# A change to a kernel

A Trainium2 kernel in raw Bass. Each change is traced through the code before it is run; then its result is given, and at the end why.

## The inputs

From the reference program:

~~~python
kernel_name = 'mk_flamingo_gated_d2_seqx_r8_9c915e'
~~~

The reference program's inputs, by name, type and shape:

~~~text
x: float32 [16, 64, 512]
ctx_4096: float32 [16, 64, 512]
mask_BxSxS2_ff1: float32 [16, 64, 64]
g_xattn: float32 [2]
g_ffn: float32 [2]
L0_xattn_Wq: float32 [64, 64]
L0_xattn_bq: float32 [64]
L0_xattn_Wk: float32 [64, 64]
L0_xattn_bk: float32 [64]
L0_xattn_Wv: float32 [64, 64]
L0_xattn_bv: float32 [64]
L0_xattn_Wo: float32 [64, 64]
L0_xattn_bo: float32 [64]
L0_ffn_gate: float32 [8, 16]
L0_ffn_kernel: float32 [512, 512]
L0_ffn_bias: float32 [512]
L0_ffn_lora_A: float32 [16, 32, 512]
L0_ffn_lora_B: float32 [16, 512, 32]
L0_ffn_lora_A_shared: float32 [32, 512]
L0_ffn_lora_B_shared: float32 [512, 32]
L1_xattn_wq: float32 [512, 4096]
L1_xattn_wk: float32 [512, 1024]
L1_xattn_wv: float32 [512, 1024]
L1_xattn_wo: float32 [4096, 512]
L1_ffn_router_w: float32 [4, 512]
L1_ffn_A: float32 [4, 16, 512]
L1_ffn_B: float32 [4, 512, 16]
~~~

## The kernel

This version passes the check below. Parts that the changes do not touch are left out, as marked.

~~~python
from contextlib import ExitStack
import numpy as np
import concourse.bass as bass
from concourse import mybir
F32 = mybir.dt.float32
F32R = mybir.dt.float32r
ALU = mybir.AluOpType
ACT = mybir.ActivationFunctionType
AX_X = mybir.AxisListType.X
P = 128
BATCH, SEQ, D = 16, 64, 512
PAIRS = BATCH * SEQ // P
# ... lines 13 to 24 stand in the diff
HALF = P // RANK
GROUPS, GH, DK = 8, 4, 128
MASKED = -1e9
HUGE = 3e38
EXPERTS, ERANK = 4, 16
MID = EXPERTS * ERANK
LORA_SCALE = 4.0
ds = bass.ds
def after(eng, sem, value):
    if not isinstance(value, int) or value > 0:
        eng.wait_ge(sem, value)
def three_passes(pe, out, weights, moving, k_steps, part=None):
    last = None
    for k in part or range(k_steps):
        wh, wl = weights(k)
        mh, ml = moving(k)
        for n, (w, m) in enumerate(((wl, mh), (wh, ml), (wh, mh))):
            last = pe.matmul(out, w, m, start=(k == 0 and n == 0), stop=(k == k_steps - 1 and n == 2))
    return last
class Pool:
    def __init__(self, nc, ctx, stage):
        self.nc, self.ctx, self.stage = nc, ctx, stage
    def sb(self, name, shape, dt=F32):
        return self.ctx.enter_context(self.nc.sbuf_tensor(f"{self.stage}_{name}", shape, dt))
    def ps(self, name, shape):
        return self.ctx.enter_context(self.nc.psum_tensor(f"{self.stage}_{name}", shape, F32))
    def sem(self, name):
        return self.ctx.enter_context(self.nc.semaphore(f"{self.stage}_{name}"))
class RowNorm:
# ... lines 54 to 59 left out
    def moments_of(self, dve, src, turn):
# ... lines 61 to 68 left out
        dve.tensor_scalar(self.moments[:, 1:2], self.moments[:, 1:2], EPS, None, ALU.add).then_inc(self.steps, 1)
# ... lines 70 to 72 left out
    def root(self, pool, turn):
        pool.wait_ge(self.steps, self.STEPS * turn + 5)
        pool.tensor_tensor(self.rstd[:], self.moments[:, 1:2], self.power[:], ALU.pow).then_inc(self.rooted, 1)
    def apply(self, dve, out, src, turn):
        dve.wait_ge(self.rooted, turn + 2)
        dve.tensor_scalar(out, src, self.moments[:, 0:1], self.rstd[:], ALU.subtract, ALU.mult)\
           .then_inc(self.applied, 1)
def tile_of(x, t):
    return x[:, ds(t, 1), :].rearrange("p o d -> p (o d)")
def layer_0_attention(nc, a, x_all, ident, gates, k_dram, v_dram, ffn):
    with ExitStack() as ctx:
        al = Pool(nc, ctx, "a")
        ctx_t = al.sb("ctx_t", [P, 2, D])
        big = ffn.lora[:].rearrange("p (k h) n -> p k (h n)", k=KT)
        ctxTh = al.sb("ctxTh", [P, KT, PAIRS * P], F32R)
        ctxTl = al.sb("ctxTl", [P, KT, PAIRS * P], F32R)
        wvh = al.sb("wvh", [P, KT, GROUPS * DK], F32R)
# ... lines 90 to 134 stand in the diff
                eng.tensor_tensor(ctxTl[:, k], big[:, k], ctxTh[:, k].bitcast(F32), ALU.subtract).then_inc(done, 1)
        wk_view = a["wk"].rearrange("(k p) n -> p k n", p=P)
        x_view = a["x"].rearrange("(t p) d -> p t d", p=P)
        ctx_view = a["ctx"].rearrange("(t p) d -> p t d", p=P)
        block = ctx.enter_context(nc.Block())
        @block.sync
        def _(sp):
            def load_wk(g):
                after(sp, s["wlo"], g)
                sp.dma_start(land[:], wk_view[:, :, ds(g * DK, DK)]).then_inc(s["wk_in"], 16)
            def load_ctx(p):
                if not isinstance(p, int) or p >= 2:
                    sp.wait_ge(s["l0v"], p - 1)
# ... lines 148 to 150 left out
            def store(g):
# ... lines 152 to 154 left out
                sp.wait_ge(s["v1_ev"], g + 1)
                sp.dma_start(v_dram[:, :, ds(g, 1), :].rearrange("g p o n -> p g (o n)"),
                             vrow[:].rearrange("p h n -> p (h n)").rearrange("p (g n) -> p g n", n=DK))\
                  .then_inc(s["v_st"], 16)
            sp.dma_start(x_all[:, 0], x_view[:, 0]).then_inc(s["x0_in"], 16)
# ... lines 160 to 163 left out
            sp.dma_start(x_all[:, 1], x_view[:, 1]).then_inc(s["x1_in"], 16)
            for k in range(KT):
                sp.wait_ge(s["ctx_lo_a" if k < KT // 2 else "ctx_lo_b"], k % (KT // 2) + 1)
                sp.dma_start(big[:, k], a["wv"][k * P:k * P + P, :]).then_inc(wv_in[k], 16)
            sp.dma_start(x_all[:, 2:], x_view[:, 2:]).then_inc(s["x_in"], 16)
# ... lines 169 to 171 left out
            sp.wait_ge(s["wv_lo"], KT)
            ffn.load(sp, a)
# ... lines 174 to 179 left out
            sp.wait_ge(s["k_st"], 16 * GROUPS)
            sp.wait_ge(s["v_st"], 16 * GROUPS)
        @block.scalar
        def _(act):
            act.wait_ge(s["zeroed"], 1)
# ... lines 185 to 191 stand in the diff
            def split_wk(g):
                act.wait_ge(s["wk_in"], 16 * g + 16)
                after(act, s["k1"], g)
                act.activation(wh[:], land[:], ACT.Copy).then_inc(s["whi"], 1)
            def take_tile(p):
                after(act, s["v1"], p)
# ... lines 198 to 256 stand in the diff
            act.wait_ge(s["ctx_lo_a"], KT // 2)
            act.wait_ge(s["ctx_lo_b"], KT // 2)
            take_tile(0)
            act.wait_ge(s["tab_in"], TABLES)
            act.activation(gates[:], gates[:], ACT.Tanh).then_inc(s["gate"], 1)
# ... lines 262 to 268 stand in the diff
            body(0, before=False)
# ... lines 270 to 280 stand in the diff
            pool.memset(kpad[:], 0.0).then_inc(s["zeroed"], 1)
# ... lines 282 to 287 stand in the diff
                pool.tensor_tensor(wl[:], land[:], wh[:].bitcast(F32), ALU.subtract).then_inc(s["wlo"], 1)
            def rotate_k(p, h):
                if isinstance(p, int) and p == 0 and h == 0:
                    pool.wait_ge(s["tab_in"], TABLES)
                pool.wait_ge(s["ksw"], 4 * p + 2 * h + 2)
                kv = ksw[:, h].rearrange("p (b q) -> p b q", q=SEQ)
                pool.tensor_tensor(kv, kv, sink[:].rearrange("p (o q) -> p o q", o=1)
                                   .broadcast_to([P, D // SEQ, SEQ]), ALU.mult).then_inc(s["kt2"], 1)
                pool.wait_ge(s["kt2"], 2 * p + h + 1)
                pool.wait_ge(s["kcos"], 2 * p + h + 1)
                pool.tensor_tensor(krot[:, h], krot[:, h], ksw[:, h], ALU.add).then_inc(s["kready"], 1)
            def x_update(p):
# ... lines 300 to 325 stand in the diff
            body(0, before=False)
            with pool.Fori(1, PAIRS - 1) as p:
                body(p)
            body(PAIRS - 1, more=False)
            x_update(PAIRS - 1)
        @block.vector
        def _(dve):
            def k_cos(p, h):
# ... lines 334 to 503 stand in the diff
        self.lora = al.sb("lora", [P, 2 * LORA_CHUNKS, D])
        self.lora_a, self.lora_b = self.lora[:, 0:LORA_CHUNKS], self.lora[:, LORA_CHUNKS:]
        self.a_all = al.sb("a_all", [P, KT, PAIRS, 2 * RANK])
        self.gcol = al.sb("gcol", [P, LORA_CHUNKS, PAIRS])
# ... lines 508 to 511 left out
    def mix_gates(self, dve):
        dve.wait_ge(self.loaded, 16 * self.LOADS)
        for c in range(LORA_CHUNKS):
            dve.tensor_tensor(self.mix[:, c], self.gcol[:, c].rearrange("p (b o) -> p b o", o=1)
                              .broadcast_to([P, PAIRS, RANK]),
                              self.eye_r[:].rearrange("p (o r) -> p o r", o=1).broadcast_to([P, PAIRS, RANK]),
                              ALU.mult).then_inc(self.mixed, 1)
    def effective_a(self, pe, bank, k):
        if k == 0:
            pe.wait_ge(self.mixed, LORA_CHUNKS)
        after(pe, self.a_ev, max(k - 1, 0))
        for c in range(LORA_CHUNKS):
            last = pe.matmul(bank, self.lora_a[:, c, k * P:k * P + P], self.mix[:, c].rearrange("p b r -> p (b r)"),
                             start=(c == 0), stop=(c == LORA_CHUNKS - 1))
        last.then_inc(self.a, 1)
# ... lines 527 to 537 left out
def layer_0_ffn(nc, a, x_all, ident, gates, xTh, xTl, ffn, att):
    with ExitStack() as ctx:
        al = Pool(nc, ctx, "f")
# ... lines 541 to 544 left out
        xn, xn2 = al.sb("xn", [P, D]), al.sb("xn2", [P, D])
# ... lines 546 to 620 left out
        def _(dve):
# ... lines 622 to 634 left out
            def low(p):
                dve.wait_ge(s["hi"], p + 1)
                cols = ds(p * P, P)
# ... lines 638 to 653 left out
        def _(pe):
            def effective_b(h):
                for c in range(LORA_CHUNKS):
                    last = pe.matmul(out_ps[:, h], mix[:, c, h * HALF:h * HALF + HALF].rearrange("p b r -> p (b r)"),
                                     lora_b[:, c], start=(c == 0), stop=(c == LORA_CHUNKS - 1))
                last.then_inc(s["eff"], 1)
            def transpose(p):
                pe.wait_ge(norm1.applied, p + 1)
                after(pe, s["t1_ev"], p)
                for k in range(KT):
                    last = pe.transpose(t1_ps[:, k], xn[:, k * P:k * P + P], ident[:])
                last.then_inc(s["t1"], 1)
# ... lines 666 to 728 left out
        self.xn = al.sb("xn", [P, 2, D])
        self.xnT = al.sb("xnT", [P, 2, KT, P])
        self.mid = al.sb("mid", [P, PAIRS, MID + EXPERTS])
        self.norm = RowNorm(al, "norm")
# ... lines 733 to 736 left out
        for half in (slice(0, MID), slice(MID, 2 * MID)):
# ... lines 738 to 748 left out
    def apply(self, dve, x_all, t):
        after(dve, self.t, t - 1)
        self.norm.apply(dve, self.xn[:, t % 2], x_all[:, t], t)
    def transpose(self, pe, ident, t_ps, t):
        if 0 <= t < PAIRS:
            pe.wait_ge(self.norm.applied, t + 1)
            after(pe, self.t_ev, t)
            for k in range(KT):
                last = pe.transpose(t_ps[:, k], self.xn[:, t % 2, k * P:k * P + P], ident[:])
            last.then_inc(self.t, 1)
# ... lines 759 to 782 left out
        self.kT = al.sb("kT", [P, PAIRS * P])
        self.vr = al.sb("vr", [P, PAIRS, DK])
        self.s = {n: al.sem(n) for n in ("tab_in", "mask_in", "wq_in", "wo_in", "k_in", "v_in", "wq_hi", "wq_lo", "q")}
# ... lines 786 to 810 left out
        h, half = i % GH, i // GH
# ... lines 812 to 818 left out
    def wq_low(self, pool, g, part=None):
# ... lines 820 to 823 left out
def layer_1_attention(nc, a, x_all, gates, ident, xTh, xTl, att, experts):
    with ExitStack() as ctx:
        al = Pool(nc, ctx, "g")
        cosq, sinq, cap, wqh, wql = att.cosq, att.sinq, att.cap, att.wqh, att.wql
        wo_land, kT, vr = att.wo_land, att.kT, att.vr
        woh, wol = al.sb("woh", [P, GH, D], F32R), al.sb("wol", [P, GH, D], F32R)
        qT = al.sb("qT", [P, BATCH, GH, SEQ])
        qcos, qsw = al.sb("qcos", [P, 2, D]), al.sb("qsw", [P, 2, D])
        S = al.sb("S", [P, PAIRS, 2, P])
        smax, ssum, srec = (al.sb(n, [P, PAIRS, 4]) for n in ("smax", "ssum", "srec"))
        PT = al.sb("PT", [P, PAIRS, 2 * P])
        oh, ol = al.sb("oh", [P, 2, GH, 2, SEQ], F32R), al.sb("ol", [P, 2, GH, 2, SEQ], F32R)
        a_ps = att.a_ps
        s_ps = [al.ps("s_ps0", [P, D]), al.ps("s_ps1", [P, D])]
        o_ps = [al.ps(f"o_ps{b}", [P, GH, SEQ]) for b in range(2)]
# ... lines 839 to 852 left out
        def bank(kind, i, first=False):
# ... lines 854 to 889 left out
            def exp(g, c):
                act.wait_ge(s["sub"], CH * g + c + 1)
                t = S[:, 2 * c:2 * c + 2]
                act.activation(t, t, ACT.Exp).then_inc(s["expd"], 1)
# ... lines 894 to 991 left out
        def _(dve):
# ... lines 993 to 1006 left out
            def rotate(g, i):
# ... lines 1008 to 1012 left out
                h, half = i % GH, i // GH
                dve.tensor_tensor(qT[:, half * 8:half * 8 + 8, h, :], qcos[:, i % 2].rearrange(per_seq, q=SEQ),
                                  qsw[:, i % 2].rearrange(per_seq, q=SEQ), ALU.add).then_inc(s["qrot"], 1)
            def rows(t, c):
                return t[:, 2 * c:2 * c + 2].rearrange("p t n -> p (t n)").rearrange("p (n o) -> p n o", o=1)\
                    .broadcast_to([P, 8, SEQ])
            def chunk(c):
                return S[:, 2 * c:2 * c + 2].rearrange("p t h n -> p (t h n)").rearrange("p (n k) -> p n k", k=SEQ)
            def stat(t, c):
                return t[:, 2 * c:2 * c + 2].rearrange("p t n -> p (t n)")
            def group(g, q=True):
                def limit(c):
                    dve.wait_ge(s["score"], CH * g + c + 1)
                    for t in range(2):
                        last = dve.tensor_tensor(
# ... lines 1028 to 1031 left out
                def less_max(c):
                    dve.wait_ge(s["cap"], CH * g + c + 1)
                    dve.tensor_reduce(stat(smax, c), chunk(c), AX_X, ALU.max).then_inc(s["mx"], 1)
                    dve.wait_ge(s["mx"], CH * g + c + 1)
                    dve.tensor_tensor(chunk(c), chunk(c), rows(smax, c), ALU.subtract).then_inc(s["sub"], 1)
                def normalise(c):
                    dve.wait_ge(s["expd"], CH * g + c + 1)
                    dve.tensor_reduce(stat(ssum, c), chunk(c), AX_X, ALU.add).then_inc(s["ssum"], 1)
                    dve.wait_ge(s["ssum"], CH * g + c + 1)
                    dve.reciprocal(stat(srec, c), stat(ssum, c)).then_inc(s["srec"], 1)
                    dve.wait_ge(s["srec"], CH * g + c + 1)
                    dve.tensor_tensor(chunk(c), chunk(c), rows(srec, c), ALU.mult).then_inc(s["norm"], 1)
# ... lines 1044 to 1048 left out
                def add(g, t):
# ... lines 1050 to 1114 left out
        def _(pe):
# ... lines 1116 to 1129 left out
            def project_q(g, i, first=False):
                if i == 0:
                    pe.wait_ge(s["wq_lo"], KT * g + KT)
                if not first:
                    wait_bank(g - 1, "q", i)
                elif i >= 2:
                    pe.wait_ge(s["qcos"], i - 1)
                att.q_tile(pe, bank("q", i, first)[:], i, xTh, xTl)
            def group(g, q=True):
                pe.wait_ge(s["k_in"], 16 * g + 16)
                for c in range(CH):
                    if c % 2 == 0:
                        pe.wait_ge(s["qrot"], QT * g + GH * (1 + c // 2))
                    if c < 2:
                        after(pe, s["pt"], PAIRS * g)
                    else:
                        pe.wait_ge(s["cap"], CH * g + c - 1)
                    for t in range(2):
                        for h in range(2):
# ... lines 1149 to 1157 stand in the diff
                    after(pe, s["olo"], 2 * (PAIRS * g + t))
                    for b in range(2):
                        r = slice(b * SEQ, b * SEQ + SEQ)
                        last = pe.matmul(o_ps[b][:].rearrange("p h q -> p (h q)"), vr[r, t, :], PT[r, t, :],
                                         start=True, stop=True)
                    last.then_inc(s["av"], 1)
                parts = (wqh, wql) if not q else (woh, wol)
                def project_out(g, t, kind="out", parts=(woh, wol)):
# ... lines 1166 to 1172 left out
                def transpose(t):
                    pe.wait_ge(s["norm"], CH * g + t // 2 + 1)
                    if t >= 2:
                        pe.wait_ge(s["pt"], PAIRS * g + t - 1)
                    for h in range(2):
                        last = pe.transpose(s_ps[t % 2][:, h * P:h * P + P], S[:, t, h], ident[:])
                    last.then_inc(s["t"], 1)
# ... lines 1180 to 1213 left out
def layer_1_ffn(nc, a, x_all, ident, gates, experts, out):
    with ExitStack() as ctx:
        al = Pool(nc, ctx, "h")
# ... lines 1217 to 1249 left out
        def _(dve):
# ... lines 1251 to 1281 left out
            def low(t):
                dve.wait_ge(s["m_hi"], t + 1)
                rows = parts[MID:, t % 2]
# ... lines 1285 to 1312 left out
def flamingo_gated(nc, a, out):
    k_dram = nc.dram_tensor("k_scratch", (GROUPS, P, PAIRS * P), F32, kind="Internal").ap()
    v_dram = nc.dram_tensor("v_scratch", (GROUPS, P, PAIRS, DK), F32, kind="Internal").ap()
    with ExitStack() as ctx:
        al = Pool(nc, ctx, "all")
        x_all = al.sb("x_all", [P, PAIRS, D])
        ident = al.sb("ident", [P, P])
        gates = al.sb("gates", [P, 4])
        ffn = FfnInputs(Pool(nc, ctx, "ffn"))
        layer_0_attention(nc, a, x_all, ident, gates, k_dram, v_dram, ffn)
        al = Pool(nc, ctx, "att")
        xTh = al.sb("xTh", [P, KT, PAIRS * P], F32R)
        xTl = al.sb("xTl", [P, KT, PAIRS * P], F32R)
        att = AttentionInputs(al, k_dram, v_dram)
        layer_0_ffn(nc, a, x_all, ident, gates, xTh, xTl, ffn, att)
        experts = Experts(Pool(nc, ctx, "exp"))
        layer_1_attention(nc, a, x_all, gates, ident, xTh, xTl, att, experts)
        layer_1_ffn(nc, a, x_all, ident, gates, experts, out)
def rotary_tables(scale):
    freq = 1.0 / np.float32(10000.0) ** (np.arange(0, DK, 2, dtype=np.float32) / np.float32(DK))
    angle = (np.arange(SEQ, dtype=np.float32)[:, None] * freq[None, :]).T.astype(np.float64)
    cos, sin = np.cos(angle) * scale, np.sin(angle) * scale
# ... lines 1335 to 1344 stand in the diff
    lower = np.arange(EXPERTS)[None, :] < np.arange(EXPERTS)[:, None]
    c["first"] = np.tile(lower.astype(np.float32).reshape(1, -1), (P, 1))
    return c
def kernel(**inputs):
    import concourse.bacc as bacc
    from concourse.bass_utils import run_bass_kernel_spmd
    i = {k: np.asarray(v) for k, v in inputs.items()}
    rows = BATCH * SEQ
    arrays = {
        "x": i["x"].reshape(rows, D),
        "ctx": i["ctx_4096"].reshape(rows, D),
# ... lines 1356 to 1380 left out
~~~

## The check

Each version is built for the chip and then run in the instruction-level simulator with its race detector on. The run must end, and the outputs must be finite and agree with the reference within bounds. A version can fail by a data race, a semaphore race, a deadlock, NaN or inf, wrong values, a read of memory that it has not written, or a refusal by the build. The simulator fills memory that was never written with NaN and refuses most reads of bytes that still belong to an earlier tile. The race detector takes semaphore waits and drains, with what follows from them, as order. Queue order serves between TensorE's matmuls and transposes, except in the row-tile case below; on another engine it does not order a compute instruction's write after an earlier compute instruction's read, whatever the distance. It also counts as data races, when nothing orders them, two engines on one PSUM bank and 32-partition quadrant, reads included; two matmuls from different row tiles of one tiling mode into one bank and quadrant; and two Pool instructions in which different Q7 cores both read or both write the same 16 partitions, the cores being counted from each operand's start partition. A wait on an engine's compute instruction covers its earlier compute instructions. Most reads of SBUF or PSUM bytes last written under another tensor's name are refused, padding included.

## Change 1, to the kernel above

~~~diff
--- before.py
+++ after.py
@@ -13,12 +13,15 @@
 KT = D // P
 EPS = 1e-5
 WIN, PAD, HD0 = 16, 8, 8
-ROWS0 = P // HD0
-PADDED = PAD + D + WIN - PAD - 1
-STRIP = 2 * ROWS0
+STRIP = 32
 STRIPS = P // STRIP
-BURSTS = WIN // STRIPS
-TAP_ORDER = [8 * half + 2 * strip + odd for half in range(2) for odd in range(2) for strip in range(STRIPS)]
+QUAD = STRIP // HD0
+STRETCH = 32
+STRETCHES = D // STRETCH
+PER_HALF = STRETCHES // 2
+SPAN = STRETCH + WIN - 1
+PITCH = 64
+PADDED = D - STRETCH + PITCH
 LORAS, RANK = 16, 32
 LORA_CHUNKS = LORAS * RANK // P
 INNER = 2 * RANK + 1
@@ -90,45 +93,42 @@
         wvl = al.sb("wvl", [P, KT, GROUPS * DK], F32R)
         w_diag = al.sb("w_diag", [P, 4, P])
         bias = al.sb("bias", [P, 4])
-        pick = al.sb("pick", [P, 2, STRIP])
+        head, qbias = al.sb("head", [P, QUAD]), al.sb("qbias", [P, QUAD])
+        band = al.sb("band", [P, SPAN])
         cosk, sink = al.sb("cosk", [P, SEQ]), al.sb("sink", [P, SEQ])
         gbo = al.sb("gbo", [P, 1])
         xn = al.sb("xn", [P, D])
         norm = RowNorm(al, "norm")
+        qx = al.sb("qx", [P, STRETCHES, QUAD, STRETCH])
         kpad, vpad = al.sb("kpad", [P, PADDED]), al.sb("vpad", [P, PADDED])
-        prod = al.sb("prod", [P, 2 * STRIPS, D])
-        sT = al.sb("sT", [P, 2, D])
-        probs = al.sb("probs", [P, 4, WIN, ROWS0])
-        smax, ssum, srec = (al.sb(n, [P, 4, ROWS0]) for n in ("smax", "ssum", "srec"))
-        rep = al.sb("rep", [P, 4, 4, P])
-        ev = al.sb("ev", [P, 4, D])
-        evs = al.sb("evs", [P, 4, D])
-        evq = al.sb("evq", [P, 2, D])
+        S = al.sb("S", [P, 2, STRIPS, PER_HALF, PITCH])
+        smax, ssum, srec = (al.sb(n, [P, STRIPS * PER_HALF]) for n in ("smax", "ssum", "srec"))
+        PT = al.sb("PT", [P, PER_HALF // 2, STRIPS, P])
+        vT = al.sb("vT", [P, 2, PER_HALF // 2, P])
+        att = al.sb("att", [P, 2, 2, PER_HALF // 2, STRETCH])
         otmp = al.sb("otmp", [P, D])
         land = al.sb("land", [P, KT, DK])
         wh, wl = al.sb("wh", [P, KT, DK], F32R), al.sb("wl", [P, KT, DK], F32R)
         tokh, tokl = al.sb("tokh", [P, KT, P], F32R), al.sb("tokl", [P, KT, P], F32R)
         ksw, krot = al.sb("ksw", [P, 2, D]), al.sb("krot", [P, 2, D])
         vrow = al.sb("vrow", [P, 2, D])
-        q_ps, k_ps = al.ps("q_ps", [P, D]), al.ps("k_ps", [P, D])
-        s_ps = al.ps("s_ps", [P, 2, D])
-        e_ps = [al.ps("e_ps0", [P, D]), al.ps("e_ps1", [P, D])]
-        e_ps = [s_ps[:, 0], s_ps[:, 1], e_ps[0][:], e_ps[1][:]]
+        s_ps = al.ps("s_ps", [P, STRIPS, D])
+        o_ps = al.ps("o_ps", [P, 2, D])
         kv_ps = [al.ps("kv_ps0", [P, D]), al.ps("kv_ps1", [P, D])]
         eff_ps = [bank[:, 0:PAIRS * RANK] for bank in kv_ps]
-        po = k_ps
+        q_ps, k_ps, v_ps = o_ps[:, 1], o_ps[:, 0], o_ps[:, 0]
         s = {n: al.sem(n) for n in (
             "x0_in", "x1_in", "x_in", "ctx_in", "small_in", "wk_in", "zeroed", "tab_in", "gate", "ctx_hi", "ctx_lo_a", "ctx_lo_b",
-            "wv_hi", "wv_lo",
-            "l0q", "l0k", "l0v", "k_ev", "v_ev", "prod", "score", "sT_ev", "sc", "mx", "sub", "expd",
-            "ssum", "srec", "norm", "rep", "e", "ev", "pair", "quad", "pick_in", "osum", "o_ev", "x_add",
+            "wv_hi", "wv_lo", "mask_in", "qbias",
+            "l0q", "l0k", "l0v", "q_ev", "k_ev", "v_ev", "score", "limited", "mx", "sub", "expd",
+            "ssum", "srec", "norm", "pt", "pt_ev", "vt", "vt_ev", "pv", "part", "att", "osum", "o_ev", "x_add",
             "whi", "wlo", "tok", "k0", "k1", "v0", "v1", "ksw", "kcos", "kt2", "kready", "v0_ev", "v1_ev",
             "k_st", "v_st")}
         ctxT_in = [al.sem(f"ctxT_in{k}") for k in range(KT)]
         wv_in = [al.sem(f"wv_in{k}") for k in range(KT)]
         SMALL = 16 * 4
         TABLES = 16 * 4
-        QUADS = WIN // 4
+        BANKS = PER_HALF // 2
         def ctx_low(eng, chunks, done):
             for k in chunks:
                 eng.wait_ge(s["ctx_hi"], k + 1)
@@ -185,7 +185,8 @@
             for h in (0, 64):
                 act.dma_start(w_diag[h:h + 64, :, h:h + 64], a["W4"].rearrange("c (n o) -> c n o", n=4)).then_inc(s["small_in"], 16)
                 act.dma_start(bias[h:h + 64, :], a["b4"]).then_inc(s["small_in"], 16)
-            act.dma_start(pick[:].rearrange("p o c -> p (o c)"), a["pick"]).then_inc(s["pick_in"], 16)
+            act.dma_start(head[:], a["head"]).then_inc(s["mask_in"], 16)
+            act.dma_start(band[:], a["band"]).then_inc(s["mask_in"], 16)
             for tensor, view in ((ident[:], a["ident"]), (cosk[:], a["cosk"]), (sink[:], a["sink"]),
                                  (gates[:], a["g4"].partition_broadcast(P))):
                 act.dma_start(tensor, view).then_inc(s["tab_in"], 16)
@@ -198,59 +199,78 @@
                 cols = ds(p * P, P)
                 act.activation(tokh[:], ctxTh[:, :, cols].bitcast(F32), ACT.Copy)
                 act.activation(tokl[:], ctxTl[:, :, cols].bitcast(F32), ACT.Copy).then_inc(s["tok"], 1)
+            def q_evacuate(p):
+                act.wait_ge(s["l0q"], p + 1)
+                for h in range(QUAD):
+                    last = act.activation(qx[:, :, h], q_ps.rearrange("p (i t) -> p i t", t=STRETCH), ACT.Identity,
+                                          bias=qbias[:, h:h + 1], scale=head[:, h:h + 1])
+                last.then_inc(s["q_ev"], 1)
             def k_evacuate(p):
                 act.wait_ge(s["l0k"], p + 1)
-                after(act, s["prod"], WIN * p)
-                act.activation(kpad[:, PAD:PAD + D], k_ps[:], ACT.Identity, bias=bias[:, 1:2]).then_inc(s["k_ev"], 1)
-            def out_evacuate(p):
-                act.wait_ge(s["osum"], QUADS * p + QUADS)
+                act.activation(kpad[:, PAD:PAD + D], k_ps, ACT.Identity, bias=bias[:, 1:2]).then_inc(s["k_ev"], 1)
+            def v_evacuate(p):
+                act.wait_ge(s["l0v"], p + 1)
+                after(act, s["vt"], 2 * p)
+                act.activation(vpad[:, PAD:PAD + D], v_ps, ACT.Identity, bias=bias[:, 2:3]).then_inc(s["v_ev"], 1)
+            def out_evacuate(p, bank):
+                act.wait_ge(s["osum"], p + 1)
                 after(act, s["x_add"], p)
-                act.activation(otmp[:], po[:], ACT.Identity, bias=gbo[:], scale=gates[:, 0:1]).then_inc(s["o_ev"], 1)
+                act.activation(otmp[:], bank, ACT.Identity, bias=gbo[:], scale=gates[:, 0:1]).then_inc(s["o_ev"], 1)
+            def exp(p, h):
+                act.wait_ge(s["sub"], 2 * p + h + 1)
+                taps = S[:, h, :, :, 0:SPAN].rearrange("p g i k -> p (g i) k")
+                act.activation(taps, taps, ACT.Exp, scale=float(HD0) ** -0.5).then_inc(s["expd"], 1)
+            def keep_turned(p, h):
+                for b in range(BANKS):
+                    act.wait_ge(s["pt"], BANKS * (2 * p + h) + b + 1)
+                    act.activation(PT[:, b].rearrange("p g n -> p (g n)"), s_ps[:, b], ACT.Copy).then_inc(s["pt_ev"], 1)
+            def keep_values(p, h):
+                act.wait_ge(s["vt"], 2 * p + h + 1)
+                act.activation(vT[:, h].rearrange("p i n -> p (i n)"), o_ps[:, 1], ACT.Copy).then_inc(s["vt_ev"], 1)
             def swap_k(p, h):
                 act.wait_ge(s["kcos"], 2 * p + h + 1)
                 after(act, s["kready"], 2 * p)
-                act.activation(ksw[0:64, h], kv_ps[1 - h][64:128, :], ACT.Copy).then_inc(s["ksw"], 1)
-                act.activation(ksw[64:128, h], kv_ps[1 - h][0:64, :], ACT.Copy).then_inc(s["ksw"], 1)
-            def v_evacuate(p):
-                act.wait_ge(s["l0v"], p + 1)
-                after(act, s["ev"], WIN * p)
-                act.activation(vpad[:, PAD:PAD + D], kv_ps[0][:], ACT.Identity, bias=bias[:, 2:3]).then_inc(s["v_ev"], 1)
+                act.activation(ksw[0:64, h], kv_ps[h][64:128, :], ACT.Copy).then_inc(s["ksw"], 1)
+                act.activation(ksw[64:128, h], kv_ps[h][0:64, :], ACT.Copy).then_inc(s["ksw"], 1)
+            def row_evacuate(p, h):
+                act.wait_ge(s[f"v{h}"], p + 1)
+                if h == 0:
+                    after(act, s["v_st"], 16 * p)
+                act.activation(vrow[:, h], kv_ps[h][:], ACT.Copy).then_inc(s[f"v{h}_ev"], 1)
             def body(p, more=True, before=True):
                 if before:
-                    split_wk(p)
-                    v_evacuate(p)
-                for h in range(2):
-                    act.wait_ge(s["score"], BURSTS * p + 2 * h + 2)
-                    after(act, s["sc"], p)
-                    act.activation(sT[:, h], s_ps[:, h], ACT.Copy).then_inc(s["sT_ev"], 1)
-                    if h == 0:
-                        swap_k(p, 0)
+                    row_evacuate(p - 1, 1)
+                    take_tile(p)
+                v_evacuate(p)
                 if before:
-                    out_evacuate(p - 1)
-                act.wait_ge(s["sub"], p + 1)
-                act.activation(probs[:], probs[:], ACT.Exp, scale=float(HD0) ** -0.5).then_inc(s["expd"], 1)
+                    keep_turned(p - 1, 1)
+                exp(p, 0)
+                keep_values(p, 0)
+                swap_k(p, 0)
                 swap_k(p, 1)
-                act.wait_ge(s["v0"], p + 1)
-                after(act, s["v_st"], 16 * p)
-                act.activation(vrow[:, 0], kv_ps[1][:], ACT.Copy).then_inc(s["v0_ev"], 1)
-                act.wait_ge(s["norm"], p + 1)
-                for w in range(WIN):
-                    after(act, s["e"], WIN * p + max(w - 3, 0))
-                    act.activation(rep[:, w % 4].rearrange("p t (h c) -> p t h c", c=HD0),
-                                   probs[:, :, w, :].rearrange("p t (h o) -> p t h o", o=1)
-                                   .broadcast_to([P, 4, ROWS0, HD0]), ACT.Copy).then_inc(s["rep"], 1)
-                    if w == 2 and more:
-                        k_evacuate(p + 1)
-                    if w == 11:
-                        act.wait_ge(s["v1"], p + 1)
-                        act.activation(vrow[:, 1], kv_ps[0][:], ACT.Copy).then_inc(s["v1_ev"], 1)
-                    if w == 13 and more:
-                        take_tile(p + 1)
+                if more:
+                    split_wk(p + 1)
+                if before:
+                    out_evacuate(p - 1, o_ps[:, 0])
+                if more:
+                    q_evacuate(p + 1)
+                exp(p, 1)
+                keep_turned(p, 0)
+                if more:
+                    k_evacuate(p + 1)
+                keep_values(p, 1)
+                row_evacuate(p, 0)
             act.wait_ge(s["small_in"], SMALL)
+            act.wait_ge(s["mask_in"], 32)
+            for h in range(QUAD):
+                last = act.activation(qbias[:, h:h + 1], head[:, h:h + 1], ACT.Copy, scale=bias[:, 0:1])
+            last.then_inc(s["qbias"], 1)
+            act.wait_ge(s["qbias"], 1)
             for k in range(KT):
                 act.wait_ge(ctxT_in[k], 16)
                 act.activation(ctxTh[:, k], big[:, k], ACT.Copy).then_inc(s["ctx_hi"], 1)
                 if k == 1:
+                    q_evacuate(0)
                     act.wait_ge(s["zeroed"], 3)
                     k_evacuate(0)
             split_wk(0)
@@ -262,7 +282,6 @@
             act.wait_ge(s["gate"], 1)
             act.activation(gbo[:], bias[:, 3:4], ACT.Copy, scale=gates[:, 0:1]).then_inc(s["gate"], 1)
             act.wait_ge(s["gate"], 2)
-            v_evacuate(0)
             for k in range(KT):
                 act.wait_ge(wv_in[k], 16)
                 act.activation(wvh[:, k], big[:, k], ACT.Copy).then_inc(s["wv_hi"], 1)
@@ -270,11 +289,13 @@
             with act.Fori(1, PAIRS - 1) as p:
                 body(p)
             body(PAIRS - 1, more=False)
+            row_evacuate(PAIRS - 1, 1)
             ffn.keep_a(act, eff_ps[0], 0)
+            keep_turned(PAIRS - 1, 1)
             ffn.keep_a(act, eff_ps[1], 1)
-            out_evacuate(PAIRS - 1)
             ffn.keep_a(act, eff_ps[0], 2)
             ffn.keep_a(act, eff_ps[1], 3)
+            out_evacuate(PAIRS - 1, s_ps[:, 0])
         @block.gpsimd
         def _(pool):
             pool.memset(w_diag[:], 0.0).then_inc(s["zeroed"], 1)
@@ -282,6 +303,7 @@
             pool.memset(vpad[:], 0.0).then_inc(s["zeroed"], 1)
             norm.start(pool)
             norm.root(pool, 0)
+            pool.memset(S[:], 0.0).then_inc(s["zeroed"], 1)
             def split_wk(g):
                 pool.wait_ge(s["whi"], g + 1)
                 after(pool, s["k1"], g)
@@ -300,26 +322,17 @@
                 pool.wait_ge(s["o_ev"], p + 1)
                 xp = tile_of(x_all, p)
                 pool.tensor_tensor(xp, xp, otmp[:], ALU.add).then_inc(s["x_add"], 1)
-            def sum_two(p, j):
-                pool.wait_ge(s["ev"], WIN * p + 2 * j + 2)
-                after(pool, s["quad"], QUADS * p + max(j // 2 - 1, 0))
-                pool.tensor_tensor(evs[:, j % 4], ev[:, 2 * j % 4], ev[:, (2 * j + 1) % 4], ALU.add)\
-                    .then_inc(s["pair"], 1)
             def body(p, more=True, before=True):
-                if before:
-                    split_wk(p)
-                    sum_two(p - 1, WIN // 2 - 1)
-                    if more:
-                        norm.root(pool, p + 1)
+                if more:
+                    norm.root(pool, p + 1)
                 rotate_k(p, 0)
+                rotate_k(p, 1)
+                if more:
+                    split_wk(p + 1)
                 if before:
                     x_update(p - 1)
-                rotate_k(p, 1)
-                for j in range(WIN // 2 - 1 if more else WIN // 2):
-                    sum_two(p, j)
             ctx_low(pool, range(KT // 2, KT), s["ctx_lo_b"])
             split_wk(0)
-            norm.root(pool, 1)
             for k in range(KT):
                 pool.wait_ge(s["wv_hi"], k + 1)
                 pool.tensor_tensor(wvl[:, k], big[:, k], wvh[:, k].bitcast(F32), ALU.subtract).then_inc(s["wv_lo"], 1)
@@ -334,170 +347,202 @@
                 dve.wait_ge(s[f"k{h}"], p + 1)
                 after(dve, s["k_st"], 16 * p)
                 dve.tensor_tensor(krot[:, h].rearrange("p (b q) -> p b q", q=SEQ),
-                                  kv_ps[1 - h][:].rearrange("p (b q) -> p b q", q=SEQ),
+                                  kv_ps[h][:].rearrange("p (b q) -> p b q", q=SEQ),
                                   cosk[:].rearrange("p (o q) -> p o q", o=1).broadcast_to([P, D // SEQ, SEQ]),
                                   ALU.mult).then_inc(s["kcos"], 1)
-            def weigh_v(p, w):
-                dve.wait_ge(s["e"], WIN * p + w + 1)
-                if w % 2 == 0:
-                    after(dve, s["pair"], 8 * p + max(w // 2 - 1, 0))
-                dve.tensor_tensor(ev[:, w % 4], e_ps[w % 4], vpad[:, w:w + D], ALU.mult).then_inc(s["ev"], 1)
-            def sum_four(p, m):
-                dve.wait_ge(s["pair"], 8 * p + 2 * m + 2)
-                after(dve, s["osum"], QUADS * p + max(m - 1, 0))
-                dve.tensor_tensor(evq[:, m % 2], evs[:, 2 * m % 4], evs[:, (2 * m + 1) % 4], ALU.add)\
-                   .then_inc(s["quad"], 1)
+            def rows(stat):
+                return stat[:].rearrange("p (n o) -> p n o", o=1).broadcast_to([P, STRIPS * PER_HALF, SPAN])
+            def taps_of(h):
+                return S[:, h, :, :, 0:SPAN].rearrange("p g i k -> p (g i) k")
+            def less_max(p, h):
+                n = 2 * p + h
+                taps = taps_of(h)
+                dve.wait_ge(s["score"], n + 1)
+                dve.tensor_tensor(taps, s_ps[:].rearrange("p g (i k) -> p (g i) k", k=PITCH)[:, :, 0:SPAN],
+                                  band[:].rearrange("p (o k) -> p o k", o=1).broadcast_to([P, STRIPS * PER_HALF, SPAN]),
+                                  ALU.min).then_inc(s["limited"], 1)
+                dve.wait_ge(s["limited"], n + 1)
+                dve.tensor_reduce(smax[:], taps, AX_X, ALU.max).then_inc(s["mx"], 1)
+                dve.wait_ge(s["mx"], n + 1)
+                dve.tensor_tensor(taps, taps, rows(smax), ALU.subtract).then_inc(s["sub"], 1)
+            def normalise(p, h):
+                n = 2 * p + h
+                taps = taps_of(h)
+                dve.wait_ge(s["expd"], n + 1)
+                dve.tensor_reduce(ssum[:], taps, AX_X, ALU.add).then_inc(s["ssum"], 1)
+                dve.wait_ge(s["ssum"], n + 1)
+                dve.reciprocal(srec[:], ssum[:]).then_inc(s["srec"], 1)
+                dve.wait_ge(s["srec"], n + 1)
+                dve.tensor_tensor(taps, taps, rows(srec), ALU.mult).then_inc(s["norm"], 1)
+            def gather(p, h):
+                n = 2 * p + h
+                dve.wait_ge(s["pv"], n + 1)
+                out = att[:, h].rearrange("p e i t -> p (e i) t")
+                heads = o_ps[:].rearrange("p e (i h t) -> p (e i) h t", h=QUAD, t=STRETCH)
+                dve.tensor_scalar(out, heads[:, :, 0], head[:, 0:1], None, ALU.mult).then_inc(s["part"], 1)
+                for q in range(1, QUAD):
+                    dve.wait_ge(s["part"], (QUAD - 1) * n + q)
+                    dve.scalar_tensor_tensor(out, heads[:, :, q], head[:, q:q + 1], out, ALU.mult, ALU.add)\
+                       .then_inc(s["part" if q < QUAD - 1 else "att"], 1)
             def body(p, more=True, before=True):
-                dve.wait_ge(s["l0q"], p + 1)
-                dve.wait_ge(s["k_ev"], p + 1)
-                for n, w in enumerate(TAP_ORDER):
-                    if n % STRIPS == 0:
-                        after(dve, s["score"], BURSTS * p + n // STRIPS - 1)
-                    dve.scalar_tensor_tensor(prod[:, n % (2 * STRIPS)], q_ps[:], bias[:, 0:1], kpad[:, w:w + D],
-                                             ALU.add, ALU.mult).then_inc(s["prod"], 1)
-                    if n in (1, 3) and before:
-                        weigh_v(p - 1, WIN - 2 + n // 2)
-                    if n == 6 and before:
-                        sum_four(p - 1, QUADS - 1)
-                    if n == 4 and not more:
-                        ffn.mix_gates(dve)
-                    if n == 8 and more:
-                        norm.moments_of(dve, tile_of(x_all, p + 1), p + 1)
-                    if n == 12 and more:
-                        norm.apply(dve, xn[:], tile_of(x_all, p + 1), p + 1)
-                    if n == 10:
-                        if not before:
-                            dve.wait_ge(s["tab_in"], TABLES)
-                        k_cos(p, 0)
-                scores = s_ps[:].rearrange("p h n -> p (h n)").rearrange("p (t w r) -> p t w r", t=4, w=WIN)
-                dve.wait_ge(s["sc"], p + 1)
-                dve.tensor_reduce(smax[:], scores.rearrange("p t w r -> p t r w"), AX_X, ALU.max).then_inc(s["mx"], 1)
-                dve.wait_ge(s["mx"], p + 1)
-                after(dve, s["rep"], WIN * p)
-                def by_row(stat):
-                    return stat[:].rearrange("p t (o r) -> p t o r", o=1).broadcast_to([P, 4, WIN, ROWS0])
-                dve.tensor_tensor(probs[:], scores, by_row(smax), ALU.subtract).then_inc(s["sub"], 1)
+                if before:
+                    gather(p - 1, 0)
+                less_max(p, 0)
+                if not before:
+                    dve.wait_ge(s["tab_in"], TABLES)
+                if more:
+                    norm.moments_of(dve, tile_of(x_all, p + 1), p + 1)
+                k_cos(p, 0)
+                if more:
+                    dve.wait_ge(s["l0q"], p + 1)
+                    norm.apply(dve, xn[:], tile_of(x_all, p + 1), p + 1)
+                normalise(p, 0)
                 k_cos(p, 1)
-                dve.wait_ge(s["expd"], p + 1)
-                dve.tensor_reduce(ssum[:], probs[:].rearrange("p t w r -> p t r w"), AX_X, ALU.add).then_inc(s["ssum"], 1)
-                dve.wait_ge(s["ssum"], p + 1)
-                dve.reciprocal(srec[:], ssum[:]).then_inc(s["srec"], 1)
-                dve.wait_ge(s["srec"], p + 1)
-                dve.tensor_tensor(probs[:], probs[:], by_row(srec), ALU.mult).then_inc(s["norm"], 1)
-                dve.wait_ge(s["v_ev"], p + 1)
-                for w in range(WIN - 2 if more else WIN):
-                    weigh_v(p, w)
-                    if w in (6, 10, 13):
-                        sum_four(p, (w - 5) // 4)
+                if before:
+                    gather(p - 1, 1)
+                less_max(p, 1)
+                if not more:
+                    ffn.mix_gates(dve)
+                normalise(p, 1)
             dve.wait_ge(s["x0_in"], 16)
             norm.moments_of(dve, x_all[:, 0], 0)
             norm.apply(dve, xn[:], x_all[:, 0], 0)
             ctx_low(dve, range(KT // 2), s["ctx_lo_a"])
-            dve.wait_ge(s["small_in"], SMALL)
+            dve.wait_ge(s["mask_in"], 32)
+            dve.wait_ge(s["zeroed"], 4)
             dve.wait_ge(s["x1_in"], 16)
             body(0, before=False)
             dve.wait_ge(s["x_in"], 16)
             with dve.Fori(1, PAIRS - 1) as p:
                 body(p)
             body(PAIRS - 1, more=False)
-            sum_four(PAIRS - 1, QUADS - 1)
+            gather(PAIRS - 1, 0)
+            gather(PAIRS - 1, 1)
         @block.tensor
         def _(pe):
-            def k_proj(h):
-                return three_passes(pe, kv_ps[1 - h][:], lambda k: (wh[:, k], wl[:, k]),
-                                    lambda k: (ctxTh[:, k, h * D:h * D + D], ctxTl[:, k, h * D:h * D + D]), KT)
-            def v_proj(h, part=None):
-                return three_passes(pe, kv_ps[1 - h][:], lambda k: (tokh[:, k], tokl[:, k]),
-                                    lambda k: (wvh[:, k, h * D:h * D + D], wvl[:, k, h * D:h * D + D]), KT, part)
-            def q_and_k(p):
+            def k_proj(p, h):
+                if h == 0:
+                    pe.wait_ge(s["wlo"], p + 1)
+                    after(pe, s["v0_ev"], p)
+                else:
+                    after(pe, s["v1_ev"], p)
+                three_passes(pe, kv_ps[h][:], lambda k: (wh[:, k], wl[:, k]),
+                             lambda k: (ctxTh[:, k, h * D:h * D + D], ctxTl[:, k, h * D:h * D + D]), KT).then_inc(s[f"k{h}"], 1)
+            def v_proj(p, h):
+                if h == 0:
+                    pe.wait_ge(s["tok"], p + 1)
+                pe.wait_ge(s["kcos"], 2 * p + h + 1)
+                pe.wait_ge(s["ksw"], 4 * p + 2 * h + 2)
+                three_passes(pe, kv_ps[h][:], lambda k: (tokh[:, k], tokl[:, k]),
+                             lambda k: (wvh[:, k, h * D:h * D + D], wvl[:, k, h * D:h * D + D]), KT).then_inc(s[f"v{h}"], 1)
+            def project_q(p):
                 pe.wait_ge(norm.applied, p + 1)
-                pe.matmul(q_ps[:], w_diag[:, 0], xn[:], start=True, stop=True).then_inc(s["l0q"], 1)
+                pe.matmul(q_ps, w_diag[:, 0], xn[:], start=True, stop=True).then_inc(s["l0q"], 1)
+            def project_k(p):
                 pe.wait_ge(s["ctx_in"], 16 * p + 16)
-                if not isinstance(p, int) or p >= 2:
-                    pe.wait_ge(s["o_ev"], p - 1)
-                pe.matmul(k_ps[:], w_diag[:, 1], tile_of(ctx_t, p % 2), start=True, stop=True).then_inc(s["l0k"], 1)
-            def out_sum(p, j):
-                pe.wait_ge(s["quad"], QUADS * p + j + 1)
-                pe.matmul(po[:], w_diag[:, 3], evq[:, j % 2], start=(j == 0), stop=(j == QUADS - 1))\
-                    .then_inc(s["osum"], 1)
+                pe.matmul(k_ps, w_diag[:, 1], tile_of(ctx_t, p % 2), start=True, stop=True).then_inc(s["l0k"], 1)
+            def project_v(p):
+                pe.matmul(v_ps, w_diag[:, 2], tile_of(ctx_t, p % 2), start=True, stop=True).then_inc(s["l0v"], 1)
+            def project_out(p, bank):
+                pe.wait_ge(s["att"], 2 * p + 2)
+                for h in range(2):
+                    last = pe.matmul(bank[:, h * (D // 2):(h + 1) * (D // 2)], w_diag[:, 3],
+                                     att[:, h].rearrange("p e i t -> p i e t"), start=True, stop=True)
+                last.then_inc(s["osum"], 1)
+            def score(p, h):
+                for i in range(PER_HALF):
+                    n = h * PER_HALF + i
+                    for g in range(STRIPS):
+                        r = slice(g * STRIP, g * STRIP + STRIP)
+                        last = pe.matmul(s_ps[:, g, i * PITCH:i * PITCH + SPAN], qx[r, n].rearrange("p h t -> p (h t)"),
+                                         kpad[r, n * STRETCH:n * STRETCH + SPAN], start=True, stop=True)
+                last.then_inc(s["score"], 1)
+            def turn(p, h):
+                pe.wait_ge(s["norm"], 2 * p + h + 1)
+                for b in range(BANKS):
+                    for g in range(STRIPS):
+                        last = pe.transpose(s_ps[:, b, g * P:g * P + P],
+                                            S[:, h, g, 2 * b:2 * b + 2].rearrange("p i k -> p (i k)"), ident[:])
+                    last.then_inc(s["pt"], 1)
+            def turn_values(p, h):
+                for b in range(BANKS):
+                    n = (h * BANKS + b) * 2 * STRETCH
+                    cols = vpad[:, n:n + PITCH]
+                    pair = bass.AP(tensor=cols.tensor, offset=cols.offset, ap=[cols.ap[0], (STRETCH, 2), (1, PITCH)])
+                    last = pe.transpose(o_ps[:, 1, b * P:b * P + P], pair, ident[:])
+                last.then_inc(s["vt"], 1)
+            def attend(p, h):
+                n = 2 * p + h
+                pe.wait_ge(s["vt_ev"], n + 1)
+                for b in range(BANKS):
+                    pe.wait_ge(s["pt_ev"], BANKS * n + b + 1)
+                    for g in range(STRIPS):
+                        c = slice(g * STRIP, g * STRIP + STRIP)
+                        for e in range(2):
+                            r = slice(e * PITCH, e * PITCH + SPAN)
+                            last = pe.matmul(o_ps[c, e, b * P:b * P + P], vT[r, h, b, c], PT[r, b, g], start=True, stop=True)
+                last.then_inc(s["pv"], 1)
             def body(p, more=True, before=True):
-                after(pe, s["v1_ev"], p)
-                pe.matmul(kv_ps[0][:], w_diag[:, 2], tile_of(ctx_t, p % 2), start=True, stop=True).then_inc(s["l0v"], 1)
+                pe.wait_ge(s["q_ev"], p + 1)
+                pe.wait_ge(s["k_ev"], p + 1)
+                after(pe, s["pt_ev"], BANKS * (2 * p - 1))
+                score(p, 0)
+                after(pe, s["att"], 2 * p - 1)
+                project_v(p)
+                if not before:
+                    pe.wait_ge(s["ctx_lo_a"], KT // 2)
+                    pe.wait_ge(s["ctx_lo_b"], KT // 2)
+                k_proj(p, 0)
+                pe.wait_ge(s["limited"], 2 * p + 1)
                 if before:
-                    pe.wait_ge(s["ev"], WIN * p - 2)
+                    turn(p - 1, 1)
+                else:
+                    pe.wait_ge(s["tab_in"], TABLES)
+                pe.wait_ge(s["v_ev"], p + 1)
+                turn_values(p, 0)
+                k_proj(p, 1)
                 if before:
-                    out_sum(p - 1, 2)
-                for burst in range(BURSTS):
-                    half, odd = divmod(burst, 2)
-                    pe.wait_ge(s["prod"], WIN * p + STRIPS * (burst + 1))
-                    for strip in range(STRIPS):
-                        last = pe.matmul(s_ps[strip * STRIP:strip * STRIP + STRIP, half], pick[:, odd],
-                                         prod[:, STRIPS * (burst % 2) + strip], start=(odd == 0), stop=(odd == 1))
-                    last.then_inc(s["score"], 1)
-                    if burst == (0 if before else 1):
-                        pe.wait_ge(s["wlo"], p + 1)
-                        after(pe, s["v0_ev"], p)
-                        if not before:
-                            pe.wait_ge(s["ctx_lo_a"], KT // 2)
-                            pe.wait_ge(s["ctx_lo_b"], KT // 2)
-                        k_proj(0).then_inc(s["k0"], 1)
-                    if burst == 1 and before:
-                        out_sum(p - 1, QUADS - 1)
-                    if burst == 2:
-                        pe.wait_ge(s["v_ev"], p + 1)
-                        k_proj(1).then_inc(s["k1"], 1)
+                    attend(p - 1, 1)
+                after(pe, s["pt_ev"], BANKS * (2 * p))
+                score(p, 1)
+                if before:
+                    pe.wait_ge(s["att"], 2 * p)
+                    project_out(p - 1, o_ps[:, 0])
+                pe.wait_ge(s["vt_ev"], 2 * p + 1)
+                if more:
+                    project_q(p + 1)
                 if not before:
-                    pe.wait_ge(s["tab_in"], TABLES)
-                pe.wait_ge(s["sT_ev"], 2 * p + 2)
-                for t in range(4):
-                    for h in range(2):
-                        c = (2 * (t % 2) + h) * P
-                        last = pe.transpose(s_ps[:, t // 2, c:c + P], sT[:, h, t * P:t * P + P], ident[:])
-                last.then_inc(s["sc"], 1)
-                pe.wait_ge(s["ksw"], 4 * p + 2)
-                pe.wait_ge(s["kcos"], 2 * p + 1)
-                pe.wait_ge(s["tok"], p + 1)
-                if isinstance(p, int) and p == 0:
                     pe.wait_ge(s["wv_lo"], KT)
-                v_proj(0).then_inc(s["v0"], 1)
+                v_proj(p, 0)
+                pe.wait_ge(s["limited"], 2 * p + 2)
+                turn(p, 0)
+                if before:
+                    pe.wait_ge(s["o_ev"], p)
                 if more:
-                    q_and_k(p + 1)
-                pe.wait_ge(s["ksw"], 4 * p + 4)
-                pe.wait_ge(s["kcos"], 2 * p + 2)
-                v_proj(1, [0])
-                for w in range(WIN):
-                    pe.wait_ge(s["rep"], WIN * p + w + 1)
-                    after(pe, s["ev"], WIN * p + max(w - 3, 0))
-                    for t in range(4):
-                        last = pe.transpose(e_ps[w % 4][:, t * P:t * P + P], rep[:, w % 4, t], ident[:])
-                    last.then_inc(s["e"], 1)
-                    if w in (2, 5, 8):
-                        k = (w + 1) // 3
-                        last = v_proj(1, [k])
-                        if k == KT - 1:
-                            last.then_inc(s["v1"], 1)
-                    if w == 10:
-                        if more:
-                            pe.wait_ge(s["k_ev"], p + 2)
-                        elif before:
-                            pe.wait_ge(s["o_ev"], p)
-                        out_sum(p, 0)
-                    if w == 13:
-                        out_sum(p, 1)
+                    project_k(p + 1)
+                    pe.wait_ge(s["q_ev"], p + 2)
+                turn_values(p, 1)
+                v_proj(p, 1)
+                if more:
+                    pe.wait_ge(s["k_ev"], p + 2)
+                attend(p, 0)
             pe.wait_ge(s["small_in"], SMALL)
-            q_and_k(0)
-            pe.wait_ge(s["pick_in"], 16)
+            project_q(0)
+            project_k(0)
             body(0, before=False)
             with pe.Fori(1, PAIRS - 1) as p:
                 body(p)
             body(PAIRS - 1, more=False)
+            pe.wait_ge(s["v0_ev"], PAIRS)
+            ffn.effective_a(pe, eff_ps[0], 0)
+            turn(PAIRS - 1, 1)
             pe.wait_ge(s["v1_ev"], PAIRS)
-            ffn.effective_a(pe, eff_ps[0], 0)
-            out_sum(PAIRS - 1, 2)
             ffn.effective_a(pe, eff_ps[1], 1)
-            out_sum(PAIRS - 1, QUADS - 1)
+            pe.wait_ge(s["att"], 2 * PAIRS - 1)
+            attend(PAIRS - 1, 1)
             ffn.effective_a(pe, eff_ps[0], 2)
             ffn.effective_a(pe, eff_ps[1], 3)
+            project_out(PAIRS - 1, s_ps[:, 0])
 class FfnInputs:
     LOADS = 5
     def __init__(self, al):
@@ -1149,9 +1194,10 @@
                             for b in range(2):
                                 n = 4 * c + 2 * t + b
                                 col = ((2 * t + h) * 2 + b) * SEQ
-                                last = pe.matmul(s_ps[c % 2][:, col:col + SEQ],
-                                                 qT[:, n, 2 * h:2 * h + 2, :].rearrange("p h q -> p (h q)"),
-                                                 kT[:, n * SEQ:n * SEQ + SEQ], start=True, stop=True)
+                                for side in range(2):
+                                    last = pe.matmul(s_ps[c % 2][side * SEQ:side * SEQ + SEQ, col:col + SEQ],
+                                                     qT[:, n, 2 * h + side, :], kT[:, n * SEQ:n * SEQ + SEQ],
+                                                     start=True, stop=True)
                     last.then_inc(s["score"], 1)
                 def attend(t):
                     pe.wait_ge(s["pt"], PAIRS * g + t + 1)
@@ -1335,10 +1381,9 @@
     return (np.concatenate([cos, cos]).astype(np.float32), np.concatenate([-sin, sin]).astype(np.float32))
 def constants():
     c = {"ident": np.eye(P, dtype=np.float32)}
-    pick = np.zeros((P, 2, STRIP), np.float32)
-    for odd in range(2):
-        pick[np.arange(P), odd, odd * ROWS0 + np.arange(P) // HD0] = 1.0
-    c["pick"] = pick.reshape(P, 2 * STRIP)
+    c["head"] = (np.arange(P)[:, None] % STRIP // HD0 == np.arange(QUAD)[None, :]).astype(np.float32)
+    tap = np.arange(SPAN)[None, :] - np.arange(P)[:, None] % STRETCH
+    c["band"] = np.where((tap >= 0) & (tap < WIN), HUGE, -HUGE).astype(np.float32)
     c["cosk"], c["sink"] = rotary_tables(1.0)
     c["cosq"], c["sinq"] = rotary_tables(float(DK) ** -0.5)
     c["eye_r"] = (np.arange(P)[:, None] % RANK == np.arange(RANK)[None, :]).astype(np.float32)
~~~

### Trace

1. The diff, in order.
   - Constants: `STRIP = 32`, `STRETCH = 32`, `SPAN = 47`, `PITCH = 64`, `PADDED = 544`.
   - Buffers: `prod`, `sT`, `probs`, `rep`, `ev*` go. `head`, `qbias`, `band`, `qx`, `S`, `PT`, `vT`, `att` come.
   - PSUM: `s_ps` has 4 banks, `o_ps` 2, `kv_ps` 2. `q_ps` is `o_ps[:, 1]`; `k_ps` and `v_ps` are `o_ps[:, 0]`.
   - Semaphores: new `mask_in`, `qbias`, `q_ev`, `limited`, `pt`, `pt_ev`, `vt`, `vt_ev`, `pv`, `part`, `att`.
   - ScalarE, Pool, VectorE and TensorE bodies are rewritten around `score`, `turn`, `turn_values`, `attend`, `gather`.
   - Layer-1 scores are split by `side` into 64-partition outputs.
   - `constants()` gives `head` and `band` in place of `pick`.

2. Space and bounds. PSUM uses 4+2+2 = 8 banks. Removed SBUF buffers are over 50 KiB; new ones are about 38 KiB (`S` 16, `qx` 8, `PT` 8, `vT` 4, `att` 2), so SBUF shrinks. `kpad` reads end at 15*32+47 = 527. In `turn_values` the last start is 448, and the pair ends at 448+32+64 = 544 = `PADDED`. Within bounds.

3. Do the new operands see only written bytes? `turn` reads all 64 columns of each `S` pitch, while `less_max` writes 47. `pool.memset(S[:], 0.0)` is the fourth `zeroed`, VectorE waits `zeroed` 4, and `turn` waits `norm`. `head` and `band` are covered by `mask_in` 32 on both ScalarE and VectorE. Closed.

4. Arithmetic. Row p of `qx` for head h is q*head + head*bias, so a strip's 32-row contraction leaves one head's 8 channels. `band` keeps taps 0..15 at `k - t`, matching the old `kpad[:, w:w + D]`. Outside, min gives -3e38; minus the maximum it stays finite, and exp gives 0. `vT` row e*64+k holds `vpad` column 256h+64b+32e+k, which is stretch 8h+2b+e at k. `PT` has the same rows. The numbers agree.

5. Row tiles. `score` writes bank g only from the row tile at partition 32g. `attend` uses rows 0..46 or 64..110 and writes bank e from row half e. Different row tiles keep to different banks, so the PSUM rule on row tiles, as the Trainium skill's page on PSUM gives it, is kept. Layer-1's `side` split contracts all 128 rows; only the column tile differs.

6. Does trip 0 move? On PE: `project_q(0)`, `project_k(0)`; `q_ev` 1 and `k_ev` 1 come from ScalarE's ctxT loop at k == 1. Then `score(0,0)`, `project_v(0)`, `k_proj(0,0)`; `limited` 1 from `less_max(0,0)`; `v_ev` 1 from `v_evacuate(0)`; `turn_values(0,0)` gives `vt` 1; `k_proj(0,1)`; `score(0,1)`. Wait `vt_ev` 1, from `keep_values(0,0)` after `exp(0,0)`. Then `project_q(1)`, where `norm.applied` 2 comes from VectorE before `normalise(0,0)`. `v_proj(0,0)` has `ksw` 2. `turn(0,0)` has `norm` 1. `project_k(1)`, `q_ev` 2, `turn_values(0,1)`, `v_proj(0,1)`, `k_ev` 2, `attend(0,0)`. ScalarE meets them in this order: `swap_k` twice, `split_wk(1)` with `k1` at 1, `q_evacuate(1)`, `exp(0,1)`, `keep_turned(0,0)`, `k_evacuate(1)`, `keep_values(0,1)`. No cycle appears here.

7. The two `o_ps` banks serve many uses, so each handover is tested. Bank 0: `project_v(0)` overwrites k after `k_ev` 1; `project_k(1)` overwrites v after `v_ev` 1; `attend(0,0)` overwrites k after `k_ev` 2. Closed. Bank 1: `turn_values(0,0)` after `q_ev` 1; `project_q(1)` after `vt_ev` 1; `turn_values(0,1)` after `q_ev` 2. Closed. What guards `attend(0,0)` overwriting the output of `turn_values(0,1)` in bank 1?

8. The reader of that output is `keep_values(0,1)`: `act.wait_ge(s["vt"], 2 * p + h + 1)` is 2, then it copies `o_ps[:, 1]` and raises `vt_ev` to 2. `attend(0,0)` has n = 0: `pe.wait_ge(s["vt_ev"], n + 1)` is 1, already met by `keep_values(0,0)`. Its other waits are `pt_ev` 1..4, from `keep_turned(0,0)`, and the body's `k_ev` 2, from `k_evacuate(1)`. On ScalarE both stand before `keep_values(0,1)`, so they cover nothing of it. `v_proj(0,1)` waits `kcos` 2 and `ksw` 4, earlier still. The first e = 1 matmul, `o_ps[c, e, b*P:...]`, therefore writes bank 1 with nothing ordering it after ScalarE's read. The 12 matmuls of `v_proj(0,1)` give time, not order.

9. Could an indirect path close it? `vt_ev` 2 is needed by PE only in `attend(0,1)`, in the next body. VectorE increments reaching PE before `attend(0,0)` (`norm` 1, `limited` 2, `kcos` 2) do not depend on `keep_values(0,1)`. No path exists, so this is a write after a foreign read, unordered, on the same bank and quadrants.

10. Middle trip, p = 1: `turn_values(1,0)` raises `vt` to 3, then `attend(0,1)` waits `vt_ev` 2 and `pt_ev` 5..8. ScalarE runs `keep_turned(0,1)`, `exp(1,0)`, then `keep_values(1,0)`. `attend(0,1)` can overwrite bank 1 before `keep_values(1,0)` reads it: the same gap. Here `exp(1,0)` stands between, so even the timing is loose, and overwritten values could reach `vT`.

11. Last trip: `attend(7,1)` waits `vt_ev` 16, and no later `turn_values` exists; that one is clean. `project_out(7)` into `s_ps[:, 0]` waits `att` 16, which follows the PV work and all the `pt_ev` reads. Closed.

12. Weighing: operands, bounds, arithmetic and first-trip progress hold. `attend` waits one `vt_ev` short of the latest transpose in `o_ps[:, 1]`, in the first pair and every later one. The PSUM page states that TensorE writing while ScalarE reads one bank and quadrant is a collision. The missing order exists on every schedule, so a data race is the expected first failure, ahead of any wrong values.

Verdict before the run: it fails with a data race (chance of passing: 5 in 100).

### Result

The version was refused by the build.

~~~text
AssertionError: matmul: the stationary operand (lhsT) lowers to [[544, 128], [32, 2], [1, 64]], which must be a [K, M] pattern with exactly one free dimension (got 3 dims including the partition dim); slice or rearrange lhsT so its free dims merge (the compiler back end: "RHS AP can only have one free dimension")
  line 421, in layer_0_attention: @block.tensor
  line 532, in _: body(0, before=False)
  line 502, in body: turn_values(p, 0)
  line 472, in turn_values: last = pe.transpose(o_ps[:, 1, b * P:b * P + P], pair, ident[:])
~~~

## Trying a fix

The message refuses the stationary operand of `pe.transpose` in `turn_values`. Its pattern [[544, 128], [32, 2], [1, 64]] is `pair`: partition step `PADDED`, two windows `STRETCH` apart, `PITCH` columns each. The windows overlap by 32 columns, so the two free dims cannot merge; the added `bass.AP` line set this off. The other printed stationary operands use contiguous free dims. This repair issues one transpose per window, into partitions `e * PITCH` onward, keeping `vT`'s row layout. Step 8's race lies behind the refusal: `attend` writes `o_ps` bank 1 before `keep_values` has read the newest transpose. Both body calls need one more `vt_ev`; the tail call must stay at 16, so the waits belong in the body, not in `attend`.

~~~diff
--- before.py
+++ after.py
@@ -468,7 +468,8 @@
                 for b in range(BANKS):
                     n = (h * BANKS + b) * 2 * STRETCH
-                    cols = vpad[:, n:n + PITCH]
-                    pair = bass.AP(tensor=cols.tensor, offset=cols.offset, ap=[cols.ap[0], (STRETCH, 2), (1, PITCH)])
-                    last = pe.transpose(o_ps[:, 1, b * P:b * P + P], pair, ident[:])
+                    for e in range(2):
+                        m = n + e * STRETCH
+                        last = pe.transpose(o_ps[e * PITCH:e * PITCH + PITCH, 1, b * P:b * P + P],
+                                            vpad[:, m:m + PITCH], ident[:])
                 last.then_inc(s["vt"], 1)
             def attend(p, h):
@@ -503,4 +504,5 @@
                 k_proj(p, 1)
                 if before:
+                    pe.wait_ge(s["vt_ev"], 2 * p + 1)
                     attend(p - 1, 1)
                 after(pe, s["pt_ev"], BANKS * (2 * p))
@@ -526,4 +528,5 @@
                 if more:
                     pe.wait_ge(s["k_ev"], p + 2)
+                pe.wait_ge(s["vt_ev"], 2 * p + 2)
                 attend(p, 0)
             pe.wait_ge(s["small_in"], SMALL)
~~~

Each transpose now has one free dim of 64 and contracts all 128 rows, so only the column tile differs within the bank; the last read still ends at 544. `vt` still rises once per half. The added waits are met by `keep_values(p, 0)` and `keep_values(p, 1)`, whose inputs come from PE work already issued, so no cycle forms. The four-dimensional moving operand of `project_out` and the left-out sync loop remain the main risks. Chance of passing: 73 in 100.

The patched version was refused by the build.

~~~text
DOES NOT COMPILE: (Matmult: I-814)Source Kernel "kernel:"File "kernel.py",line 472 [INTERNAL_ERROR] [NCC_IBIR151] PSUM partition on transpose matrix multiplication outputs must be 0, got partition 64 instead!
[cut]
~~~

### A second try, on top of the first

The first try cured the first fault: the overlapping pattern is gone. Its patch fell short, because the replacement it chose is illegal in another way. NCC_IBIR151 names line 472 and says that a transpose output must start at PSUM partition 0, but got 64. That is the e = 1 window, whose output starts at `e * PITCH` = 64. The e = 0 window and the printed transposes in `turn` start at partition 0. `vT` still needs the second window on rows 64 to 127, since `attend` reads rows `e * PITCH` onward. This repair reaches those rows without transpose mode. An ordinary matmul computes `lhsT.T @ rhs`, so a `vpad` window against `ident` yields the same turned block, and layer 1's `side` split already writes matmul outputs at partition 64.

~~~diff
--- before.py
+++ after.py
@@ -470,6 +470,6 @@
                     for e in range(2):
                         m = n + e * STRETCH
-                        last = pe.transpose(o_ps[e * PITCH:e * PITCH + PITCH, 1, b * P:b * P + P],
-                                            vpad[:, m:m + PITCH], ident[:])
+                        last = pe.matmul(o_ps[e * PITCH:e * PITCH + PITCH, 1, b * P:b * P + P],
+                                         vpad[:, m:m + PITCH], ident[:], start=True, stop=True)
                 last.then_inc(s["vt"], 1)
             def attend(p, h):
~~~

Each output is [64, 128] from a 128-row contraction, with a single free dim on both operands. Every sum holds one value times 1.0 and zeros, and `vpad` is finite because its padding is zeroed, so the values should match the transpose within bounds. The blocks use disjoint partitions or columns, and nothing accumulates, so `start=True` harms none. The `vt_ev` waits stay. Later refusals, or a wait in the left-out sync lines, remain possible. Chance of passing: 77 in 100.

The patched version passed the check.

The run confirms that the turned values, written as plain matmuls into both halves of `o_ps[:, 1]`, build and agree with the reference in the simulator; the patched version was not run on a chip. The patch cures the refused operand. The two `vt_ev` waits follow from the code, but no run tested them alone. Given up are transpose mode for `vpad` and the overlap of `attend` with the latest `keep_values`.

## Why change 1 failed

The deciding rule comes from the build's message: a stationary operand is a `[K, M]` pattern with one free dimension. Before the change nothing here could break it, since the transposes took plain slices such as `sT[:, h, t * P:t * P + P]` and `rep[:, w % 4, t]`.

The race behind it falls under the rule in the Trainium skill's page on PSUM: TensorE may not write a bank and quadrant while ScalarE reads it.

On a chip. The build refuses this version, so no program exists and nothing reaches a chip.

The trace in hindsight. Step 2's figures are right, but it stopped short. It worked out the ends of this very operand, "the pair ends at 448+32+64 = 544", and closed it as "Within bounds". Step 3 asked only who wrote the new operands' bytes, and step 12 then said that operands hold. The shape of `pair` as a stationary operand was never tested.

The printed `ap=[cols.ap[0], (STRETCH, 2), (1, PITCH)]` showed two free dimensions whose step 32 cannot absorb a run of 64. The other stationary operands of the new code do merge, such as `qx[r, n].rearrange("p h t -> p (h t)")`, and that contrast was there to see.

The race of steps 8 to 10 follows from the printed waits, but no run showed it: the build stopped first. The patched version orders it with waits for `vt_ev` at `2 * p + 1` and `2 * p + 2`, each one more than `attend` itself asks for. Even a real race ranks behind a build refusal, so step 12's ranking failed too.

To carry over. When a change hands `matmul` or `transpose` a stationary pattern, hand-built or sliced, check that its free dimensions merge into one (outer step equal to the inner step times the inner count) as well as that it stays in bounds. Overlapping windows, here step 32 with a run of 64, do not merge.
